# A change to a kernel

A Trainium2 kernel in raw Bass. Each change is traced through the code before it is run; then its result is given, and at the end why.

## The inputs

The reference program's inputs, by name, type and shape:

~~~text
x: float32 [16, 512, 256]
adj: float32 [16, 512, 512]
L0_gnn_W1: float32 [256, 256]
L0_gnn_b1: float32 [256]
L0_gnn_W2: float32 [256, 256]
L0_gnn_b2: float32 [256]
L0_gnn_W3: float32 [256, 256]
L0_gnn_b3: float32 [256]
L1_gnn_Wq: float32 [256, 256]
L1_gnn_bq: float32 [256]
L1_gnn_Wk: float32 [256, 256]
L1_gnn_bk: float32 [256]
L1_gnn_Wv: float32 [256, 256]
L1_gnn_bv: float32 [256]
L1_gnn_Wo: float32 [256, 256]
L1_gnn_bo: float32 [256]
~~~

## The kernel

This version passes the check below.

~~~python
from contextlib import ExitStack
import numpy as np
import concourse.bass as bass
from concourse import mybir
F32 = mybir.dt.float32
F32R = mybir.dt.float32r
ALU = mybir.AluOpType
ACT = mybir.ActivationFunctionType
P = 128
HEADS = 8
EPS = 1e-5
ADJ_T, AX, H1, S2, H2, S3, OUT3, X_T, K0, Q0, V, K1, Q1 = 0, 4, 6, 8, 10, 12, 14, 16, 18, 19, 20, 22, 23
JOBS = 24
JOB_BANKS = 3
PARTS = [2 if j in (AX, AX + 1, H2, H2 + 1, OUT3, OUT3 + 1) else 1 for j in range(JOBS)]
PLAN = {
    0: [(0, 0), (1, 0)], 1: [(2, 0), (3, 0)],
    2: [(AX, 0)], 3: [(AX, 1)], 4: [(AX + 1, 0)], 6: [(AX + 1, 1)],
    7: [(H1, 0)], 8: [(H1 + 1, 0)],
    10: [(S2, 0)], 11: [(S2 + 1, 0)],
    12: [(H2, 0)], 14: [(H2, 1)], 15: [(H2 + 1, 0)], 16: [(H2 + 1, 1)],
    18: [(S3, 0)], 19: [(S3 + 1, 0)],
    20: [(OUT3, 0)], 21: [(OUT3, 1)], 22: [(OUT3 + 1, 0)], 23: [(OUT3 + 1, 1)],
    25: [(X_T, 0), (X_T + 1, 0)],
    26: [(K0, 0)], 27: [(Q0, 0)], 28: [(V, 0)], 29: [(V + 1, 0)], 30: [(K1, 0)], 31: [(Q1, 0)],
}
assert [x for i in sorted(PLAN) for x in PLAN[i]] == [(j, k) for j in range(JOBS) for k in range(PARTS[j])]
RELU_JOBS = (H1, H1 + 1, H2, H2 + 1)
VECTOR_ONLY = (OUT3, OUT3 + 1, V, V + 1)
SCALAR_JOBS = [j for j in range(JOBS) if j not in VECTOR_ONLY]
EXP_LAG, TRANSPOSE_LAG = 1, 4
RINV_LAG, PV_LAG, CTX_LAG, WO_LAG, Y2_LAG, STATS2_LAG, NORM2_LAG = 6, 9, 9, 10, 11, 11, 12
STATS1_LAG, NORM1_LAG = 0, 1
DRAIN_SLOTS = NORM2_LAG - 3
def gcn_attention_kernel(nc, x, adj, W1, b1, W2, b2, W3, b3, Wq, bq, Wk, bk, Wv, bv, Wo, bo, out):
    B, N, F = x.shape
    NT, FC = N // P, F // P
    DH = F // HEADS
    GROUP = P // DH
    GROUPS = HEADS // GROUP
    SLOTS = HEADS * NT
    STEPS = SLOTS // GROUP
    TERMS = P // DH
    assert (NT, FC, DH, GROUP, GROUPS, TERMS) == (4, 2, 32, 4, 2, 4)
    SCORE_SCALE = 2.0 * DH ** -0.5
    STACK_DMAS = 2 * TERMS
    ACT_COPIES = 3
    x_v = x.rearrange("b (t p) f -> b p t f", p=P)
    adj_v = adj.rearrange("b (t p) m -> b p t m", p=P)
    out_v = out.rearrange("b (t p) f -> b p t f", p=P)
    with ExitStack() as ctx:
        def sb(name, shape, dt=F32):
            return ctx.enter_context(nc.sbuf_tensor(name, shape, dt))
        def sem(name):
            return ctx.enter_context(nc.semaphore(name))
        ident = sb("ident", [P, P])
        adj_in = sb("adj_in", [P, NT, N])
        mask = sb("mask", [P, NT, N])
        adjT = [sb(f"adjT_{k}", [P, NT, N], F32R) for k in "hl"]
        x_in = sb("x_in", [P, NT, F])
        xs = [sb(f"xs_{k}", [P, NT * F], F32R) for k in "hl"]
        xb = sb("xb", [P, NT, F])
        prod = [sb(f"prod_{k}", [P, NT * F], F32R) for k in "hl"]
        hid = sb("hid", [P, FC, N])
        hids = [sb(f"hids_{k}", [P, FC, N], F32R) for k in "hl"]
        y1 = sb("y1", [P, 2, 2, F])
        xn = sb("xn", [P, NT, F])
        res = sb("res", [P, NT, F])
        qk = {t: [sb(f"{t}_{k}", [P, GROUPS, N], F32R) for k in "hl"] for t in "qk"}
        stack = {t: sb(f"{t}_stack", [P, HEADS, N], F32R) for t in "qk"}
        v_new = sb("v_new", [P, NT, F])
        v_use = sb("v_use", [P, NT, F])
        masked = sb("masked", [P, 2, N])
        probs = sb("probs", [P, 4, N])
        probsT = sb("probsT", [P, 2, GROUP, N])
        ctxT = sb("ctxT", [P, GROUPS, NT, P])
        rinvT = sb("rinvT", [P, P])
        y2 = sb("y2", [P, 2, F])
        out_sb = sb("out_sb", [P, 2, F])
        w_gcn = [sb(f"w_gcn_{k}", [P, 3, FC, F], F32R) for k in "hl"]
        w_qkv = [sb(f"w_qkv_{k}", [P, 3, FC, F], F32R) for k in "hl"]
        w_o = sb("w_o", [P, FC, F])
        b_cols = sb("b_cols", [P, 4, FC])
        b_rows = sb("b_rows", [P, 3, F])
        rowmax = sb("rowmax", [P, GROUP])
        shift = sb("shift", [P, GROUP])
        rowsum = sb("rowsum", [P, 2, GROUP])
        rinv = sb("rinv", [P, 2, GROUP])
        rinv_wide = sb("rinv_wide", [P, P])
        stats1 = sb("stats1", [P, 2, 2, 6])
        mv1 = sb("mv1", [P, 2, 2, 2])
        ve1 = sb("ve1", [P, 2, 2])
        rstd1 = sb("rstd1", [P, 2, 2])
        stats2 = sb("stats2", [P, 2, 6])
        mv2 = sb("mv2", [P, 2, 2])
        ve2 = sb("ve2", [P, 2, 1])
        rstd2 = sb("rstd2", [P, 2, 1])
        minus_half = sb("minus_half", [P, 2])
        staged = probsT[:, :, :, :].rearrange("p a h n -> p (a h n)")[:, 0:7 * FC * F]\
            .rearrange("p (w c f) -> p w c f", w=7, c=FC)
        b_staged = masked[0:2 * FC, :, 0:P]
        b_by_feature = masked[0:2 * FC, 0, P:2 * P]
        def ps(name):
            return ctx.enter_context(nc.psum_tensor(name, [P, N], F32))
        score_ps = [ps("score0"), ps("score1")]
        turn_ps = [ps("turn0"), ps("turn1")]
        ctx_ps = ps("ctx_ps")
        ctx_acc, rinv_ps, wo_ps = ctx_ps[:, 0:P], ctx_ps[:, P:2 * P], ctx_ps[:, 2 * P:2 * P + F]
        job_ps = [ps(f"job{k}") for k in range(JOB_BANKS)]
        w_loaded = sem("w_loaded")
        ident_zero, ident_ready = sem("ident_zero"), sem("ident_ready")
        b_ordered = sem("b_ordered")
        w_turned, w_hi, w_ready = sem("w_turned"), sem("w_hi"), sem("w_ready")
        x_loaded, adj_loaded = sem("x_loaded"), sem("adj_loaded")
        mask_loaded = [sem(f"mask_loaded{t}") for t in range(NT)]
        stack_ready = [sem(f"stack_ready{g}") for g in range(GROUPS)]
        v_ready = [sem(f"v_ready{g}") for g in range(GROUPS)]
        out_stored = [sem(f"out_stored{k}") for k in range(2)]
        x_hi, x_lo, xb_ready, res_ready = sem("x_hi"), sem("x_lo"), sem("xb_ready"), sem("res_ready")
        job_made, job_hi, job_done = sem("job_made"), sem("job_hi"), sem("job_done")
        hid_hi = sem("hid_hi")
        stats1_ready, mv1_ready = sem("stats1_ready"), sem("mv1_ready")
        ve1_ready, rstd1_ready, xn_ready = sem("ve1_ready"), sem("rstd1_ready"), sem("xn_ready")
        scores_made, masked_ready, shift_ready = sem("scores_made"), sem("masked_ready"), sem("shift_ready")
        probs_ready, turned = sem("probs_ready"), sem("turned")
        copied_act, copied_dve = sem("copied_act"), sem("copied_dve")
        rinv_raw, rinv_ready, pv_made, rinvT_ready, ctx_ready = (
            sem("rinv_raw"), sem("rinv_ready"), sem("pv_made"), sem("rinvT_ready"), sem("ctx_ready"))
        wo_made, y2_ready, stats2_ready, mv2_ready = (
            sem("wo_made"), sem("y2_ready"), sem("stats2_ready"), sem("mv2_ready"))
        ve2_ready, rstd2_ready, out_ready = sem("ve2_ready"), sem("rstd2_ready"), sem("out_ready")
        def exists(graph):
            b, off = graph
            return not isinstance(b, int) or 0 <= b + off < B
        def due(graph, per_graph, count):
            b, off = graph
            n = b * per_graph + (off * per_graph + count)
            return None if isinstance(n, int) and n <= 0 else n
        def held(eng, value):
            return eng.to_reg(value) if value is not None and not isinstance(value, int) else value
        def ago(b, slot, lag):
            return ((b, 0), slot - lag) if slot >= lag else ((b, -1), slot - lag + SLOTS)
        def iterations(eng, iteration, last_looped):
            iteration(-1)
            iteration(0)
            with eng.Fori(1, last_looped + 1) as b:
                iteration(b)
            for b in range(last_looped + 1, B):
                iteration(b)
            iteration(B)
        def slots(b):
            return range(DRAIN_SLOTS if isinstance(b, int) and b == B else SLOTS)
        def jobs_in(slot):
            return [j for j, part in PLAN.get(slot, []) if part == PARTS[j] - 1]
        def scalar_count(j):
            return sum(k <= j for k in SCALAR_JOBS)
        def act_copies(slot):
            return ACT_COPIES * (slot // GROUP) + min(slot % GROUP, ACT_COPIES)
        def split_target(j):
            if j < AX:
                return [t[:, j, :] for t in adjT]
            if j < H1:
                return [t[:, (j - AX) * N:(j - AX + 1) * N] for t in prod]
            if S2 <= j < H2:
                return [t[:, (j - S2) * N:(j - S2 + 1) * N] for t in prod]
            if S3 <= j < OUT3:
                return [t[:, (j - S3) * N:(j - S3 + 1) * N] for t in prod]
            if X_T <= j < K0:
                return [t[:, (j - X_T) * N:(j - X_T + 1) * N] for t in xs]
            raise ValueError(j)
        block = ctx.enter_context(nc.Block())
        @block.sync
        def _(sp):
            for n, w in enumerate((W1, W2, W3, Wq, Wk, Wv, Wo)):
                sp.dma_start(staged[:, n, :, :], w.rearrange("(c p) f -> p c f", p=P)).then_inc(w_loaded, 16)
            sp.dma_start(x_in[:], x_v[0]).then_inc(x_loaded, 16)
            sp.dma_start(adj_in[:], adj_v[0]).then_inc(adj_loaded, 16)
            for n, v in enumerate((b1, b2, bq, bk)):
                sp.dma_start(b_staged[FC * (n % 2):FC * (n % 2 + 1), n // 2, :], v.rearrange("(c p) -> c p", p=P)).then_inc(w_loaded, 16)
            for n, v in enumerate((b3, bv, bo)):
                sp.dma_start(b_rows[:, n, :], v.partition_broadcast(P)).then_inc(w_loaded, 16)
            def load_inputs(b):
                graph = (b, 2)
                if not exists(graph):
                    return
                n = held(sp, due((b, 1), JOBS, ADJ_T + NT))
                sp.wait_ge(ident_ready, 1)
                sp.wait_ge(job_made, n)
                sp.dma_start(adj_in[:], adj_v[b + 2]).then_inc(adj_loaded, 16)
                n = held(sp, due((b, 1), NT, NT))
                sp.wait_ge(ident_ready, 1)
                sp.wait_ge(xb_ready, n)
                sp.dma_start(x_in[:], x_v[b + 2]).then_inc(x_loaded, 16)
            def load_mask(b, t):
                if exists((b, 1)):
                    if (n := held(sp, due((b, 0), SLOTS, SLOTS - (NT - 1 - t) * GROUP))) is not None:
                        sp.wait_ge(ident_ready, 1)
                        sp.wait_ge(masked_ready, n)
                    sp.dma_start(mask[:, t, :], adj_v[b + 1, :, t, :]).then_inc(mask_loaded[t], 16)
            def stack_group(b, g, t):
                if exists((b, 1)):
                    n = held(sp, due((b, 1), JOBS, {"k": (K0, K1), "q": (Q0, Q1)}[t][g] + 1))
                    sp.wait_ge(ident_ready, 1)
                    sp.wait_ge(job_done, n)
                    if (n := held(sp, due((b, 0), SLOTS, SLOTS // GROUPS * (g + 1)))) is not None:
                        sp.wait_ge(ident_ready, 1)
                        sp.wait_ge(scores_made, n)
                    for term in range(TERMS):
                        part = qk[t][term % 2 if t == "q" else term // 2]
                        sp.dma_start(
                            stack[t][DH * term:DH * (term + 1), GROUP * g:GROUP * (g + 1), :].bitcast(F32),
                            part[:, g, :].bitcast(F32)).then_inc(stack_ready[g], 16)
            def copy_v(b, g):
                if exists((b, 1)):
                    n = held(sp, due((b, 1), JOBS, V + 2))
                    sp.wait_ge(ident_ready, 1)
                    sp.wait_ge(job_done, n)
                    if (n := held(sp, due((b, 0), STEPS, NT * (g + 1)))) is not None:
                        sp.wait_ge(ident_ready, 1)
                        sp.wait_ge(pv_made, n)
                    cols = slice(g * P, (g + 1) * P)
                    sp.dma_start(v_use[:, :, cols], v_new[:, :, cols]).then_inc(v_ready[g], 16)
            def store(graph, t):
                if exists(graph):
                    b, off = graph
                    n = held(sp, due(graph, NT, t + 1))
                    sp.wait_ge(ident_ready, 1)
                    sp.wait_ge(out_ready, n)
                    sp.dma_start(out_v[b + off, :, t, :], out_sb[:, t % 2, :]).then_inc(out_stored[t % 2], 16)
            def iteration(b):
                load_mask_of_previous = not isinstance(b, int) or b >= 0
                if load_mask_of_previous:
                    stack_group(b - 1, 1, "k")
                    store((b, -1), 1)
                    stack_group(b - 1, 1, "q")
                    load_mask(b - 1, NT - 1)
                    store((b, -1), 2)
                load_first = not isinstance(b, int) or b >= -1
                if load_first:
                    load_inputs(b)
                if load_mask_of_previous:
                    copy_v(b - 1, 1)
                    store((b, -1), 3)
                if isinstance(b, int) and b == B:
                    return
                load_mask(b, 0)
                store((b, 0), 0)
                load_mask(b, 1)
                stack_group(b, 0, "k")
                stack_group(b, 0, "q")
                copy_v(b, 0)
                load_mask(b, 2)
            iterations(sp, iteration, B - 3)
            for k in range(2):
                n = held(sp, due((B - 1, 0), 16 * NT // 2, 16 * NT // 2))
                sp.wait_ge(ident_ready, 1)
                sp.wait_ge(out_stored[k], n)
        @block.tensor
        def _(pe):
            def three(dst, lhs, rhs, chunks, part=0, parts=1, sources=None):
                for c in range(chunks // parts * part, chunks // parts * (part + 1)):
                    if sources is not None:
                        graph, of_chunk = sources
                        pe.wait_ge(job_done, due(graph, JOBS, of_chunk[c] + 1))
                    for i, j in ((0, 0), (0, 1), (1, 0)):
                        last = pe.matmul(dst, lhs(i, c), rhs(j, c), start=(c == 0 and i + j == 0),
                                         stop=(c == chunks - 1 and i == 1))
                return last
            x_part = [t[:].rearrange("p (t f) -> p t f", t=NT) for t in xs]
            xT_part = [t[:].rearrange("p (c n) -> p c n", c=FC) for t in xs]
            axT_part = [t[:].rearrange("p (c n) -> p c n", c=FC) for t in prod]
            sup_part = [t[:].rearrange("p (t f) -> p t f", t=NT) for t in prod]
            pe.wait_ge(w_loaded, 16 * 14)
            pe.wait_ge(ident_ready, 1)
            for n, bank in enumerate((*job_ps, score_ps[0])):
                for e in range(FC):
                    for c in range(FC):
                        last = pe.transpose(bank[:, (FC * e + c) * P:(FC * e + c + 1) * P],
                                            staged[:, 3 + n, c, e * P:(e + 1) * P], ident[:])
                last.then_inc(w_turned, 1)
            pe.transpose(score_ps[1][:, 0:2 * FC], b_staged[:, 0, :], ident[0:2 * FC, 0:2 * FC])
            pe.wait_ge(b_ordered, 1)
            pe.transpose(score_ps[1][:, 2 * FC:4 * FC], b_by_feature,
                         ident[0:2 * FC, 0:2 * FC]).then_inc(w_turned, 1)
            def job(b, j, part):
                graph = (b, 1)
                if not exists(graph):
                    return
                bank = job_ps[j % JOB_BANKS]
                if part == 0 and (n := due(graph, JOBS, j - JOB_BANKS + 1)) is not None:
                    pe.wait_ge(job_done, n)
                if j == ADJ_T:
                    pe.wait_ge(adj_loaded, due(graph, 16, 16))
                by_chunk = {AX: (0, 1, 2, 3), H1: (AX, AX + 1), S2: (H1, H1 + 1), H2: (S2, S2, S2 + 1, S2 + 1),
                            S3: (H2, H2 + 1), OUT3: (S3, S3, S3 + 1, S3 + 1), K0: (X_T, X_T + 1)}.get(j)
                sources = None if by_chunk is None else (graph, by_chunk)
                if j < AX:
                    for t in range(NT):
                        last = pe.transpose(bank[:, t * P:(t + 1) * P],
                                            adj_in[:, t, j * P:(j + 1) * P], ident[:])
                elif j < H1:
                    if j == AX and part == 0:
                        pe.wait_ge(x_hi, due(graph, 1, 1))
                        pe.wait_ge(x_lo, due(graph, NT, NT))
                    f = j - AX
                    last = three(bank[:], lambda i, m: x_part[i][:, m, f * P:(f + 1) * P],
                                 lambda i, m: adjT[i][:, m, :], NT, part, PARTS[j], sources)
                elif j < S2:
                    f = j - H1
                    last = three(bank[:], lambda i, c: w_gcn[i][:, 0, c, f * P:(f + 1) * P],
                                 lambda i, c: axT_part[i][:, c, :], FC, sources=sources)
                elif j < H2 or S3 <= j < OUT3:
                    layer = 1 if j < H2 else 2
                    for t in range(2):
                        n = 2 * (j - (S2 if j < H2 else S3)) + t
                        last = three(bank[:, t * F:(t + 1) * F],
                                     lambda i, c: hids[i][:, c, n * P:(n + 1) * P],
                                     lambda i, c: w_gcn[i][:, layer, c, :], FC, sources=sources)
                elif j < S3:
                    f = j - H2
                    last = three(bank[:], lambda i, m: sup_part[i][:, m, f * P:(f + 1) * P],
                                 lambda i, m: adjT[i][:, m, :], NT, part, PARTS[j], sources)
                elif j < X_T:
                    n = 2 * (j - OUT3) + part
                    last = three(bank[:, part * F:(part + 1) * F],
                                 lambda i, m: adjT[i][:, m, n * P:(n + 1) * P],
                                 lambda i, m: sup_part[i][:, m, :], NT, sources=sources)
                elif j < K0:
                    if j == X_T:
                        pe.wait_ge(xn_ready, due(graph, NT, NT))
                    for t in range(NT):
                        last = pe.transpose(bank[:, t * P:(t + 1) * P],
                                            xn[:, t, (j - X_T) * P:(j - X_T + 1) * P], ident[:])
                elif j in (V, V + 1):
                    for t in range(2):
                        n = 2 * (j - V) + t
                        last = three(bank[:, t * F:(t + 1) * F],
                                     lambda i, c: xT_part[i][:, c, n * P:(n + 1) * P],
                                     lambda i, c: w_qkv[i][:, 2, c, :], FC)
                else:
                    g = 0 if j < V else 1
                    w = 0 if j in (Q0, Q1) else 1
                    last = three(bank[:], lambda i, c: w_qkv[i][:, w, c, g * P:(g + 1) * P],
                                 lambda i, c: xT_part[i][:, c, :], FC, sources=sources)
                if part == PARTS[j] - 1:
                    last.then_inc(job_made, 1)
            def scores(b, i):
                graph = (b, 0)
                if not exists(graph):
                    return
                step, h = divmod(i, GROUP)
                g, t = divmod(step, NT)
                if i % (SLOTS // GROUPS) == 0:
                    pe.wait_ge(stack_ready[g], due(graph, 16 * STACK_DMAS, 16 * STACK_DMAS))
                if (n := due(graph, SLOTS, i - 1)) is not None:
                    pe.wait_ge(masked_ready, n)
                head = GROUP * g + h
                pe.matmul(score_ps[i % 2][:], stack["q"][:, head, t * P:(t + 1) * P],
                          stack["k"][:, head, :], start=True, stop=True).then_inc(scores_made, 1)
            def turn(b, i):
                graph, k = ago(b, i, TRANSPOSE_LAG)
                if not exists(graph):
                    return
                pe.wait_ge(probs_ready, due(graph, SLOTS, k + 1))
                if (k - 2) % GROUP < ACT_COPIES:
                    if (n := due(graph, ACT_COPIES * STEPS, act_copies(k - 1))) is not None:
                        pe.wait_ge(copied_act, n)
                else:
                    if (n := due(graph, STEPS, (k - 1) // GROUP)) is not None:
                        pe.wait_ge(copied_dve, n)
                for c in range(NT):
                    last = pe.transpose(turn_ps[k % 2][:, c * P:(c + 1) * P],
                                        probs[:, k % 4, c * P:(c + 1) * P], ident[:])
                last.then_inc(turned, 1)
            def context(b, i):
                if (i - PV_LAG) % GROUP:
                    return
                graph, k = ago(b, i, PV_LAG)
                if not exists(graph):
                    return
                step = k // GROUP
                g, t = divmod(step, NT)
                pe.wait_ge(copied_act, due(graph, ACT_COPIES * STEPS, ACT_COPIES * (step + 1)))
                pe.wait_ge(copied_dve, due(graph, STEPS, step + 1))
                if t == 0:
                    pe.wait_ge(v_ready[g], due(graph, 16, 16))
                if (n := due(graph, STEPS, step)) is not None:
                    pe.wait_ge(ctx_ready, n)
                if (n := due(graph, NT, max(step - NT, 0))) is not None:
                    pe.wait_ge(y2_ready, n)
                for c in range(NT):
                    for h in range(GROUP):
                        col = g * P + DH * h
                        pe.matmul(ctx_acc[DH * h:DH * (h + 1), :], v_use[:, c, col:col + DH],
                                  probsT[:, step % 2, h, c * P:(c + 1) * P],
                                  start=(c == 0), stop=(c == NT - 1), tile_position=(0, DH * h))
                pe.wait_ge(rinv_ready, due(graph, STEPS, step + 1))
                pe.transpose(rinv_ps, rinv_wide[:], ident[:]).then_inc(pv_made, 1)
            def out_product(b, i):
                if (i - WO_LAG) % GROUP:
                    return
                graph, k = ago(b, i, WO_LAG)
                step = k // GROUP
                g, t = divmod(step, NT)
                if not exists(graph) or g != GROUPS - 1:
                    return
                pe.wait_ge(ctx_ready, due(graph, STEPS, step + 1))
                for e in range(FC):
                    last = pe.matmul(wo_ps, ctxT[:, e, t, :], w_o[:, e, :], start=(e == 0), stop=(e == FC - 1))
                last.then_inc(wo_made, 1)
            def iteration(b):
                for i in slots(b):
                    scores(b, i)
                    turn(b, i)
                    context(b, i)
                    for j, part in PLAN.get(i, []):
                        job(b, j, part)
                    out_product(b, i)
            pe.wait_ge(w_ready, 9)
            iterations(pe, iteration, B - 2)
        @block.scalar
        def _(act):
            def copy_turned(b, i):
                graph, k = ago(b, i, TRANSPOSE_LAG)
                step, h = divmod(k, GROUP)
                if not exists(graph) or h >= ACT_COPIES:
                    return
                act.wait_ge(turned, due(graph, SLOTS, k + 1))
                if (n := due(graph, STEPS, step - 1)) is not None:
                    act.wait_ge(pv_made, n)
                act.activation(probsT[:, step % 2, h, :], turn_ps[k % 2][:], ACT.Copy).then_inc(copied_act, 1)
            def exponentials(b, i):
                graph, k = ago(b, i, EXP_LAG)
                if not exists(graph):
                    return
                step, h = divmod(k, GROUP)
                act.wait_ge(shift_ready, due(graph, SLOTS, k + 1))
                if (n := due(graph, SLOTS, k - 3)) is not None:
                    act.wait_ge(turned, n)
                if h == 0 and (n := due(graph, STEPS, step - 1)) is not None:
                    act.wait_ge(rinv_raw, n)
                act.activation(probs[:, k % 4, :], masked[:, k % 2, :], ACT.Exp, bias=shift[:, h:h + 1],
                               scale=SCORE_SCALE, accum_out=rowsum[:, step % 2, h:h + 1]).then_inc(probs_ready, 1)
            def job(b, j):
                graph = (b, 1)
                if not exists(graph) or j in VECTOR_ONLY:
                    return
                bank = job_ps[j % JOB_BANKS][:]
                act.wait_ge(job_made, due(graph, JOBS, j + 1))
                if j in RELU_JOBS:
                    layer, f = (0, j - H1) if j < S2 else (1, j - H2)
                    if (n := due(graph, JOBS, S2 if layer else H2 + 2 - JOBS)) is not None:
                        act.wait_ge(job_done, n)
                    act.activation(hid[:, f, :], bank, ACT.Relu, bias=b_cols[:, layer, f:f + 1]).then_inc(job_hi, 1)
                elif j in (K0, Q0, K1, Q1):
                    g = 0 if j < V else 1
                    t = "q" if j in (Q0, Q1) else "k"
                    if (n := due(graph, 16 * STACK_DMAS, 0)) is not None:
                        act.wait_ge(stack_ready[g], n)
                    act.activation(qk[t][0][:, g, :], bank, ACT.Identity,
                                   bias=b_cols[:, 2 + (t == "k"), g:g + 1]).then_inc(job_hi, 1)
                else:
                    act.activation(split_target(j)[0], bank, ACT.Copy).then_inc(job_hi, 1)
            def iteration(b):
                for i in slots(b):
                    copy_turned(b, i)
                    exponentials(b, i)
                    for j in jobs_in(i):
                        job(b, j)
            act.wait_ge(w_ready, 9)
            iterations(act, iteration, B - 2)
        @block.vector
        def _(dve):
            dve.wait_ge(w_loaded, 16 * 14)
            dve.tensor_copy(b_by_feature.rearrange("n (d h) -> n d h", h=GROUP),
                            b_staged[:, 1, :].rearrange("n (h d) -> n d h", h=GROUP)).then_inc(b_ordered, 1)
            dve.tensor_copy(w_gcn[0][:], staged[:, 0:3, :, :]).then_inc(w_hi, 1)
            dve.wait_ge(w_hi, 1)
            dve.tensor_tensor(w_gcn[1][:], staged[:, 0:3, :, :], w_gcn[0][:].bitcast(F32),
                              ALU.subtract).then_inc(w_ready, 1)
            for n, bank in enumerate((*job_ps, score_ps[0])):
                turned_w = bank[:].rearrange("p (e f) -> p e f", e=FC)
                dve.wait_ge(w_turned, n + 1)
                for e in range(FC if n < 3 else 0):
                    split = "(g h d) -> g d h" if n < 2 else "(g h d) -> g h d"
                    hi, lo = (w_qkv[i][:, n, e, :].rearrange("p (g a b) -> p g a b", g=GROUPS,
                                                             a=DH if n < 2 else GROUP) for i in range(2))
                    src = turned_w[:, e, :].rearrange(f"p {split}".replace("-> ", "-> p "), g=GROUPS, h=GROUP)
                    dve.tensor_copy(hi, src).then_inc(w_hi, 1)
                    dve.wait_ge(w_hi, FC * n + e + 2)
                    dve.tensor_tensor(lo, src, hi.bitcast(F32), ALU.subtract).then_inc(w_ready, 1)
                if n == 3:
                    dve.tensor_copy(w_o[:], turned_w).then_inc(w_ready, 1)
            dve.wait_ge(w_turned, 5)
            dve.tensor_copy(b_cols[:].rearrange("p n c -> p (n c)"), score_ps[1][:, 0:4 * FC]).then_inc(w_ready, 1)
            def mask_scores(b, i):
                graph = (b, 0)
                if not exists(graph):
                    return
                t = i // GROUP % NT
                made = held(dve, due(graph, SLOTS, i + 1))
                used = held(dve, due(graph, SLOTS, i - 1))
                loaded = held(dve, due(graph, 16, 16))
                dve.wait_ge(ident_ready, 1)
                dve.wait_ge(scores_made, made)
                if used is not None:
                    dve.wait_ge(probs_ready, used)
                if i % GROUP == 0 and i < SLOTS // GROUPS:
                    dve.wait_ge(mask_loaded[t], loaded)
                dve.tensor_tensor_reduce(masked[:, i % 2, :], score_ps[i % 2][:], mask[:, t, :], 1.0,
                                         float(np.finfo(np.float32).min), ALU.mult, ALU.max,
                                         rowmax[:, i % GROUP:i % GROUP + 1]).then_inc(masked_ready, 1)
            def copy_turned(b, i):
                graph, k = ago(b, i, TRANSPOSE_LAG)
                step, h = divmod(k, GROUP)
                if not exists(graph) or h < ACT_COPIES:
                    return
                dve.wait_ge(turned, due(graph, SLOTS, k + 1))
                if (n := due(graph, STEPS, step - 1)) is not None:
                    dve.wait_ge(pv_made, n)
                dve.tensor_copy(probsT[:, step % 2, h, :], turn_ps[k % 2][:]).then_inc(copied_dve, 1)
            def reciprocals(b, i):
                if (i - RINV_LAG) % GROUP:
                    return
                graph, k = ago(b, i, RINV_LAG)
                if not exists(graph):
                    return
                step = k // GROUP
                dve.wait_ge(probs_ready, due(graph, SLOTS, GROUP * (step + 1)))
                dve.reciprocal(rinv[:, step % 2, :], rowsum[:, step % 2, :]).then_inc(rinv_raw, 1)
                dve.wait_ge(rinv_raw, due(graph, STEPS, step + 1))
                if (n := due(graph, STEPS, step)) is not None:
                    dve.wait_ge(pv_made, n)
                dve.tensor_copy(rinv_wide[:].rearrange("p (h d) -> p h d", h=GROUP),
                                rinv[:, step % 2, :].unsqueeze(2).to_broadcast([P, GROUP, DH]))\
                    .then_inc(rinv_ready, 1)
            def normalise_context(b, i):
                if (i - CTX_LAG) % GROUP:
                    return
                graph, k = ago(b, i, CTX_LAG)
                if not exists(graph):
                    return
                step = k // GROUP
                g, t = divmod(step, NT)
                dve.wait_ge(pv_made, due(graph, STEPS, step + 1))
                dve.tensor_copy(rinvT[:], rinv_ps).then_inc(rinvT_ready, 1)
                dve.wait_ge(rinvT_ready, due(graph, STEPS, step + 1))
                dve.tensor_tensor(ctxT[:, g, t, :], ctx_acc, rinvT[:], ALU.mult).then_inc(ctx_ready, 1)
            def residual2(b, i):
                if (i - Y2_LAG) % GROUP:
                    return
                graph, k = ago(b, i, Y2_LAG)
                g, t = divmod(k // GROUP, NT)
                if not exists(graph) or g != GROUPS - 1:
                    return
                dve.wait_ge(wo_made, due(graph, NT, t + 1))
                dve.wait_ge(res_ready, due(graph, NT, NT))
                dve.tensor_tensor(y2[:, t % 2, :], wo_ps, res[:, t, :], ALU.add).then_inc(y2_ready, 1)
            def moments2(b, i):
                if (i - STATS2_LAG) % GROUP:
                    return
                graph, k = ago(b, i, STATS2_LAG)
                g, t = divmod(k // GROUP, NT)
                if not exists(graph) or g != GROUPS - 1:
                    return
                dve.wait_ge(y2_ready, due(graph, NT, t + 1))
                dve.bn_stats(stats2[:, t % 2, :], y2[:, t % 2, :]).then_inc(stats2_ready, 1)
                n = held(dve, due(graph, NT, t + 1))
                dve.wait_ge(ident_ready, 1)
                dve.wait_ge(stats2_ready, n)
                dve.bn_aggr(mv2[:, t % 2, :], stats2[:, t % 2, :]).then_inc(mv2_ready, 1)
            def normalise2(b, i):
                if (i - NORM2_LAG) % GROUP:
                    return
                graph, k = ago(b, i, NORM2_LAG)
                g, t = divmod(k // GROUP, NT)
                if not exists(graph) or g != GROUPS - 1:
                    return
                dve.wait_ge(rstd2_ready, due(graph, NT, t + 1))
                if (n := due(graph, 16 * NT // 2, 16 * (t // 2))) is not None:
                    dve.wait_ge(out_stored[t % 2], n)
                dve.tensor_scalar(out_sb[:, t % 2, :], y2[:, t % 2, :], mv2[:, t % 2, 0:1], rstd2[:, t % 2, 0:1],
                                  ALU.subtract, ALU.mult).then_inc(out_ready, 1)
            def split_x(b):
                graph = (b, 1)
                if exists(graph):
                    dve.wait_ge(x_loaded, due(graph, 16, 16))
                    if (n := due(graph, JOBS, 0)) is not None:
                        dve.wait_ge(job_made, n)
                    dve.tensor_copy(xs[0][:], x_in[:].rearrange("p t f -> p (t f)")).then_inc(x_hi, 1)
            def job(b, j):
                graph = (b, 1)
                if not exists(graph):
                    return
                bank = job_ps[j % JOB_BANKS][:]
                if j in VECTOR_ONLY:
                    dve.wait_ge(job_made, due(graph, JOBS, j + 1))
                else:
                    dve.wait_ge(job_hi, due(graph, len(SCALAR_JOBS), scalar_count(j)))
                if j in RELU_JOBS:
                    f = j - (H1 if j < S2 else H2)
                    order = (H1, H1 + 1, H2, H2 + 1).index(j)
                    dve.tensor_copy(hids[0][:, f, :], hid[:, f, :]).then_inc(hid_hi, 1)
                    dve.wait_ge(hid_hi, due(graph, len(RELU_JOBS), order + 1))
                    dve.tensor_tensor(hids[1][:, f, :], hid[:, f, :], hids[0][:, f, :].bitcast(F32),
                                      ALU.subtract).then_inc(job_done, 1)
                elif j in (K0, Q0, K1, Q1):
                    g = 0 if j < V else 1
                    t = "q" if j in (Q0, Q1) else "k"
                    dve.scalar_tensor_tensor(out=qk[t][1][:, g, :], in0=bank,
                                             scalar=b_cols[:, 2 + (t == "k"), g:g + 1],
                                             in1=qk[t][0][:, g, :].bitcast(F32),
                                             op0=ALU.add, op1=ALU.subtract).then_inc(job_done, 1)
                elif j in (V, V + 1):
                    for g in range(GROUPS):
                        if (n := due(graph, 16, 0)) is not None:
                            dve.wait_ge(v_ready[g], n)
                    n = 2 * (j - V)
                    dve.tensor_tensor(v_new[:, n:n + 2, :], bank.rearrange("p (t f) -> p t f", t=2),
                                      b_rows[:, 1:2, :].to_broadcast([P, 2, F]), ALU.add).then_inc(job_done, 1)
                elif j in (OUT3, OUT3 + 1):
                    a = j - OUT3
                    dve.wait_ge(xb_ready, due(graph, NT, 2 * a + 2))
                    dve.tensor_tensor(y1[:, a, :, :], bank.rearrange("p (t f) -> p t f", t=2),
                                      xb[:, 2 * a:2 * a + 2, :], ALU.add).then_inc(job_done, 1)
                else:
                    hi, lo = split_target(j)
                    dve.tensor_tensor(lo, bank, hi.bitcast(F32), ALU.subtract).then_inc(job_done, 1)
            def moments1(b, a):
                graph = (b, 1)
                if exists(graph):
                    dve.wait_ge(job_done, due(graph, JOBS, OUT3 + a + 1))
                    for t in range(2):
                        dve.bn_stats(stats1[:, a, t, :], y1[:, a, t, :]).then_inc(stats1_ready, 1)
                    for t in range(2):
                        n = held(dve, due(graph, NT, 2 * a + t + 1))
                        dve.wait_ge(ident_ready, 1)
                        dve.wait_ge(stats1_ready, n)
                        dve.bn_aggr(mv1[:, a, t, :], stats1[:, a, t, :]).then_inc(mv1_ready, 1)
            def normalise1(b, a):
                graph = (b, 1)
                if not exists(graph):
                    return
                dve.wait_ge(rstd1_ready, due(graph, 2, a + 1))
                if (n := due(graph, NT, 0)) is not None:
                    dve.wait_ge(res_ready, n)
                for t in range(2):
                    dve.tensor_scalar(xn[:, 2 * a + t, :], y1[:, a, t, :], mv1[:, a, t, 0:1],
                                      rstd1[:, a, t:t + 1], ALU.subtract, ALU.mult).then_inc(xn_ready, 1)
            def iteration(b):
                for i in slots(b):
                    mask_scores(b, i)
                    if i == 0:
                        split_x(b)
                    copy_turned(b, i)
                    reciprocals(b, i)
                    normalise_context(b, i)
                    residual2(b, i)
                    for j in jobs_in(i):
                        job(b, j)
                    for a in range(2):
                        if OUT3 + a in jobs_in(i - STATS1_LAG):
                            moments1(b, a)
                        if OUT3 + a in jobs_in(i - NORM1_LAG):
                            normalise1(b, a)
                    moments2(b, i)
                    normalise2(b, i)
            iterations(dve, iteration, B - 2)
        @block.gpsimd
        def _(pool):
            pool.memset(ident[:], 0.0).then_inc(ident_zero, 1)
            pool.memset(minus_half[:], -0.5).then_inc(ident_zero, 1)
            pool.wait_ge(ident_zero, 2)
            pool.affine_select(out=ident[:], in_=ident[:], compare_op=ALU.not_equal, fill=1.0, base=0,
                               pattern=[[-1, P]], channel_multiplier=1).then_inc(ident_ready, 1)
            def shifts(b, i):
                graph = (b, 0)
                if exists(graph):
                    h = i % GROUP
                    n = held(pool, due(graph, SLOTS, i + 1))
                    pool.wait_ge(ident_ready, 1)
                    pool.wait_ge(masked_ready, n)
                    pool.tensor_scalar(shift[:, h:h + 1], rowmax[:, h:h + 1], -SCORE_SCALE, None,
                                       ALU.mult).then_inc(shift_ready, 1)
            def lo_of_x(b, t):
                graph = (b, 1)
                if exists(graph):
                    pool.wait_ge(x_hi, due(graph, 1, 1))
                    cols = slice(t * F, (t + 1) * F)
                    pool.tensor_tensor(xs[1][:, cols], x_in[:, t, :], xs[0][:, cols].bitcast(F32),
                                       ALU.subtract).then_inc(x_lo, 1)
            def x_with_bias(b, t):
                graph = (b, 1)
                if exists(graph):
                    if (n := due(graph, JOBS, OUT3 + 2 - JOBS)) is not None:
                        pool.wait_ge(job_done, n)
                    pool.tensor_tensor(xb[:, t, :], x_in[:, t, :], b_rows[:, 0, :], ALU.add).then_inc(xb_ready, 1)
            def residual(b, t):
                graph = (b, 0)
                if exists(graph):
                    pool.wait_ge(xn_ready, due(graph, NT, NT))
                    if (n := due(graph, NT, 0)) is not None:
                        pool.wait_ge(y2_ready, n)
                    pool.tensor_tensor(res[:, t, :], xn[:, t, :], b_rows[:, 2, :], ALU.add).then_inc(res_ready, 1)
            def rstd_1(b, a):
                graph = (b, 1)
                if exists(graph):
                    n = held(pool, due(graph, NT, 2 * a + 2))
                    pool.wait_ge(ident_ready, 1)
                    pool.wait_ge(mv1_ready, n)
                    pool.tensor_scalar(ve1[:, a, :], mv1[:, a, :, 1], EPS, None, ALU.add).then_inc(ve1_ready, 1)
                    pool.wait_ge(ve1_ready, due(graph, 2, a + 1))
                    pool.tensor_tensor(rstd1[:, a, :], ve1[:, a, :], minus_half[:], ALU.pow).then_inc(rstd1_ready, 1)
            def rstd_2(b, i):
                if (i - STATS2_LAG) % GROUP:
                    return
                graph, k = ago(b, i, STATS2_LAG)
                g, t = divmod(k // GROUP, NT)
                if not exists(graph) or g != GROUPS - 1:
                    return
                n = held(pool, due(graph, NT, t + 1))
                pool.wait_ge(ident_ready, 1)
                pool.wait_ge(mv2_ready, n)
                pool.tensor_scalar(ve2[:, t % 2, :], mv2[:, t % 2, 1:2], EPS, None, ALU.add).then_inc(ve2_ready, 1)
                pool.wait_ge(ve2_ready, due(graph, NT, t + 1))
                pool.tensor_tensor(rstd2[:, t % 2, :], ve2[:, t % 2, :], minus_half[:, 0:1],
                                   ALU.pow).then_inc(rstd2_ready, 1)
            def iteration(b):
                for i in slots(b):
                    shifts(b, i)
                    rstd_2(b, i)
                    if i < 2:
                        lo_of_x(b, 2 * i)
                        lo_of_x(b, 2 * i + 1)
                    elif 4 <= i < 8:
                        x_with_bias(b, i - 4)
                    elif 9 <= i < 13:
                        residual(b, i - 9)
                    for a in range(2):
                        if OUT3 + a in jobs_in(i - STATS1_LAG):
                            rstd_1(b, a)
            pool.wait_ge(w_loaded, 16 * 14)
            iterations(pool, iteration, B - 2)
_INS = ["x", "adj", "L0_gnn_W1", "L0_gnn_b1", "L0_gnn_W2", "L0_gnn_b2", "L0_gnn_W3", "L0_gnn_b3",
        "L1_gnn_Wq", "L1_gnn_bq", "L1_gnn_Wk", "L1_gnn_bk", "L1_gnn_Wv", "L1_gnn_bv", "L1_gnn_Wo", "L1_gnn_bo"]
def kernel(**inputs):
    import concourse.bacc as _bacc
    from concourse.bass_utils import run_bass_kernel_spmd as _run
    nc = _bacc.Bacc("TRN2", target_bir_lowering=False, num_devices=1)
    arrays, args = {}, []
    for name in _INS:
        a = np.ascontiguousarray(inputs[name])
        arrays[f"in_{name}"] = a
        args.append(nc.dram_tensor(f"in_{name}", a.shape, mybir.dt.from_np(a.dtype), kind="ExternalInput").ap())
    out = nc.dram_tensor("out", inputs["x"].shape, F32, kind="ExternalOutput").ap()
    gcn_attention_kernel(nc, *args, out)
    r = _run(nc, [arrays], core_ids=[0])
    return r.results[0]["out"]
~~~

## The check

Each version is built for the chip and then run in the instruction-level simulator with its race detector on. The run must end, and the outputs must be finite and agree with the reference within bounds. A version can fail by a data race, a semaphore race, a deadlock, NaN or inf, wrong values, a read of memory that it has not written, or a refusal by the build. The simulator fills memory that was never written with NaN and refuses most reads of bytes that still belong to an earlier tile.

## Change 1, to the kernel above

~~~diff
--- before.py
+++ after.py
@@ -9,10 +9,11 @@
 P = 128
 HEADS = 8
 EPS = 1e-5
-ADJ_T, AX, H1, S2, H2, S3, OUT3, X_T, K0, Q0, V, K1, Q1 = 0, 4, 6, 8, 10, 12, 14, 16, 18, 19, 20, 22, 23
-JOBS = 24
+ADJ_T, AX, H1, S2, H2, S3, OUT3, X_T, K0, Q0, V, K1, Q1 = 0, 4, 6, 8, 10, 12, 14, 18, 20, 21, 22, 24, 25
+JOBS = 26
 JOB_BANKS = 3
-PARTS = [2 if j in (AX, AX + 1, H2, H2 + 1, OUT3, OUT3 + 1) else 1 for j in range(JOBS)]
+BANK = [j % JOB_BANKS for j in range(JOBS)]
+PARTS = [2 if j in (AX, AX + 1, H2, H2 + 1) else 1 for j in range(JOBS)]
 PLAN = {
     0: [(0, 0), (1, 0)], 1: [(2, 0), (3, 0)],
     2: [(AX, 0)], 3: [(AX, 1)], 4: [(AX + 1, 0)], 6: [(AX + 1, 1)],
@@ -20,17 +21,17 @@
     10: [(S2, 0)], 11: [(S2 + 1, 0)],
     12: [(H2, 0)], 14: [(H2, 1)], 15: [(H2 + 1, 0)], 16: [(H2 + 1, 1)],
     18: [(S3, 0)], 19: [(S3 + 1, 0)],
-    20: [(OUT3, 0)], 21: [(OUT3, 1)], 22: [(OUT3 + 1, 0)], 23: [(OUT3 + 1, 1)],
+    20: [(OUT3, 0)], 21: [(OUT3 + 1, 0)], 22: [(OUT3 + 2, 0)], 23: [(OUT3 + 3, 0)],
     25: [(X_T, 0), (X_T + 1, 0)],
     26: [(K0, 0)], 27: [(Q0, 0)], 28: [(V, 0)], 29: [(V + 1, 0)], 30: [(K1, 0)], 31: [(Q1, 0)],
 }
 assert [x for i in sorted(PLAN) for x in PLAN[i]] == [(j, k) for j in range(JOBS) for k in range(PARTS[j])]
 RELU_JOBS = (H1, H1 + 1, H2, H2 + 1)
-VECTOR_ONLY = (OUT3, OUT3 + 1, V, V + 1)
+VECTOR_ONLY = (*range(OUT3, X_T), V, V + 1)
 SCALAR_JOBS = [j for j in range(JOBS) if j not in VECTOR_ONLY]
 EXP_LAG, TRANSPOSE_LAG = 1, 4
 RINV_LAG, PV_LAG, CTX_LAG, WO_LAG, Y2_LAG, STATS2_LAG, NORM2_LAG = 6, 9, 9, 10, 11, 11, 12
-STATS1_LAG, NORM1_LAG = 0, 1
+NORM1_LAG = 1
 DRAIN_SLOTS = NORM2_LAG - 3
 def gcn_attention_kernel(nc, x, adj, W1, b1, W2, b2, W3, b3, Wq, bq, Wk, bk, Wv, bv, Wo, bo, out):
     B, N, F = x.shape
@@ -152,6 +153,8 @@
             return range(DRAIN_SLOTS if isinstance(b, int) and b == B else SLOTS)
         def jobs_in(slot):
             return [j for j, part in PLAN.get(slot, []) if part == PARTS[j] - 1]
+        def last_in_bank(j):
+            return max(k if k < j else k - JOBS for k in range(JOBS) if k != j and BANK[k] == BANK[j])
         def scalar_count(j):
             return sum(k <= j for k in SCALAR_JOBS)
         def act_copies(slot):
@@ -244,12 +247,12 @@
                 if isinstance(b, int) and b == B:
                     return
                 load_mask(b, 0)
-                store((b, 0), 0)
                 load_mask(b, 1)
                 stack_group(b, 0, "k")
                 stack_group(b, 0, "q")
+                load_mask(b, 2)
+                store((b, 0), 0)
                 copy_v(b, 0)
-                load_mask(b, 2)
             iterations(sp, iteration, B - 3)
             for k in range(2):
                 n = held(sp, due((B - 1, 0), 16 * NT // 2, 16 * NT // 2))
@@ -286,8 +289,8 @@
                 graph = (b, 1)
                 if not exists(graph):
                     return
-                bank = job_ps[j % JOB_BANKS]
-                if part == 0 and (n := due(graph, JOBS, j - JOB_BANKS + 1)) is not None:
+                bank = job_ps[BANK[j]]
+                if part == 0 and (n := due(graph, JOBS, last_in_bank(j) + 1)) is not None:
                     pe.wait_ge(job_done, n)
                 if j == ADJ_T:
                     pe.wait_ge(adj_loaded, due(graph, 16, 16))
@@ -321,8 +324,8 @@
                     last = three(bank[:], lambda i, m: sup_part[i][:, m, f * P:(f + 1) * P],
                                  lambda i, m: adjT[i][:, m, :], NT, part, PARTS[j], sources)
                 elif j < X_T:
-                    n = 2 * (j - OUT3) + part
-                    last = three(bank[:, part * F:(part + 1) * F],
+                    n = j - OUT3
+                    last = three(bank[:, 0:F],
                                  lambda i, m: adjT[i][:, m, n * P:(n + 1) * P],
                                  lambda i, m: sup_part[i][:, m, :], NT, sources=sources)
                 elif j < K0:
@@ -445,7 +448,7 @@
                 graph = (b, 1)
                 if not exists(graph) or j in VECTOR_ONLY:
                     return
-                bank = job_ps[j % JOB_BANKS][:]
+                bank = job_ps[BANK[j]][:]
                 act.wait_ge(job_made, due(graph, JOBS, j + 1))
                 if j in RELU_JOBS:
                     layer, f = (0, j - H1) if j < S2 else (1, j - H2)
@@ -592,7 +595,7 @@
                 graph = (b, 1)
                 if not exists(graph):
                     return
-                bank = job_ps[j % JOB_BANKS][:]
+                bank = job_ps[BANK[j]][:]
                 if j in VECTOR_ONLY:
                     dve.wait_ge(job_made, due(graph, JOBS, j + 1))
                 else:
@@ -618,25 +621,24 @@
                     n = 2 * (j - V)
                     dve.tensor_tensor(v_new[:, n:n + 2, :], bank.rearrange("p (t f) -> p t f", t=2),
                                       b_rows[:, 1:2, :].to_broadcast([P, 2, F]), ALU.add).then_inc(job_done, 1)
-                elif j in (OUT3, OUT3 + 1):
-                    a = j - OUT3
-                    dve.wait_ge(xb_ready, due(graph, NT, 2 * a + 2))
-                    dve.tensor_tensor(y1[:, a, :, :], bank.rearrange("p (t f) -> p t f", t=2),
-                                      xb[:, 2 * a:2 * a + 2, :], ALU.add).then_inc(job_done, 1)
                 else:
                     hi, lo = split_target(j)
                     dve.tensor_tensor(lo, bank, hi.bitcast(F32), ALU.subtract).then_inc(job_done, 1)
-            def moments1(b, a):
-                graph = (b, 1)
-                if exists(graph):
-                    dve.wait_ge(job_done, due(graph, JOBS, OUT3 + a + 1))
-                    for t in range(2):
-                        dve.bn_stats(stats1[:, a, t, :], y1[:, a, t, :]).then_inc(stats1_ready, 1)
-                    for t in range(2):
-                        n = held(dve, due(graph, NT, 2 * a + t + 1))
-                        dve.wait_ge(ident_ready, 1)
-                        dve.wait_ge(stats1_ready, n)
-                        dve.bn_aggr(mv1[:, a, t, :], stats1[:, a, t, :]).then_inc(mv1_ready, 1)
+            def residual1(b, t):
+                graph = (b, 1)
+                if not exists(graph):
+                    return
+                a, k = divmod(t, 2)
+                dve.wait_ge(job_made, due(graph, JOBS, OUT3 + t + 1))
+                dve.wait_ge(xb_ready, due(graph, NT, t + 1))
+                dve.tensor_tensor(y1[:, a, k, :], job_ps[BANK[OUT3 + t]][:, 0:F], xb[:, t, :],
+                                  ALU.add).then_inc(job_done, 1)
+                dve.wait_ge(job_done, due(graph, JOBS, OUT3 + t + 1))
+                dve.bn_stats(stats1[:, a, k, :], y1[:, a, k, :]).then_inc(stats1_ready, 1)
+                n = held(dve, due(graph, NT, t + 1))
+                dve.wait_ge(ident_ready, 1)
+                dve.wait_ge(stats1_ready, n)
+                dve.bn_aggr(mv1[:, a, k, :], stats1[:, a, k, :]).then_inc(mv1_ready, 1)
             def normalise1(b, a):
                 graph = (b, 1)
                 if not exists(graph):
@@ -652,17 +654,19 @@
                     mask_scores(b, i)
                     if i == 0:
                         split_x(b)
+                    for a in range(2):
+                        if OUT3 + 2 * a + 1 in jobs_in(i - NORM1_LAG):
+                            normalise1(b, a)
+                    for j in jobs_in(i):
+                        if OUT3 <= j < X_T:
+                            residual1(b, j - OUT3)
                     copy_turned(b, i)
                     reciprocals(b, i)
                     normalise_context(b, i)
                     residual2(b, i)
                     for j in jobs_in(i):
-                        job(b, j)
-                    for a in range(2):
-                        if OUT3 + a in jobs_in(i - STATS1_LAG):
-                            moments1(b, a)
-                        if OUT3 + a in jobs_in(i - NORM1_LAG):
-                            normalise1(b, a)
+                        if not OUT3 <= j < X_T:
+                            job(b, j)
                     moments2(b, i)
                     normalise2(b, i)
             iterations(dve, iteration, B - 2)
@@ -692,7 +696,7 @@
             def x_with_bias(b, t):
                 graph = (b, 1)
                 if exists(graph):
-                    if (n := due(graph, JOBS, OUT3 + 2 - JOBS)) is not None:
+                    if (n := due(graph, JOBS, X_T - JOBS)) is not None:
                         pool.wait_ge(job_done, n)
                     pool.tensor_tensor(xb[:, t, :], x_in[:, t, :], b_rows[:, 0, :], ALU.add).then_inc(xb_ready, 1)
             def residual(b, t):
@@ -737,7 +741,7 @@
                     elif 9 <= i < 13:
                         residual(b, i - 9)
                     for a in range(2):
-                        if OUT3 + a in jobs_in(i - STATS1_LAG):
+                        if OUT3 + 2 * a + 1 in jobs_in(i):
                             rstd_1(b, a)
             pool.wait_ge(w_loaded, 16 * 14)
             iterations(pool, iteration, B - 2)
~~~

### Trace

1. Hunks in order.
- Constants: OUT3 becomes four one-part jobs 14..17, X_T 18-19, K0 20, Q0 21, V 22-23, K1 24, Q1 25; JOBS 26; BANK list added; STATS1_LAG dropped.
- PLAN and VECTOR_ONLY: slots 20..23 hold jobs 14..17.
- `last_in_bank`: new wait count on `job_done`.
- Sync: `store((b, 0), 0)` and `copy_v(b, 0)` move after `load_mask(b, 2)`.
- PE: bank lookup, bank-free wait, OUT3 matmuls into columns 0:F.
- ACT and DVE: bank lookup.
- DVE: `residual1` replaces the OUT3 branch and `moments1`; it and `normalise1` move earlier in the slot.
- Pool: `x_with_bias` waits for X_T - JOBS; `rstd_1` fires on job OUT3+2a+1.

2. Does the PLAN assert hold? Two-part jobs are 4, 5, 10 and 11, each with parts 0 and 1 listed. Slots 20..23 give 14..17 with part 0, slot 25 gives 18 and 19, and slots 26..31 give 20, 21, 22, 23, 24, 25. The sequence is complete, and no remaining line reads STATS1_LAG.

3. 26 is not a multiple of 3, so can a bank be reused too early at the graph boundary? Bank 0 holds 0,3,...,24, bank 1 holds 1,...,25, bank 2 holds 2,...,23.
- `last_in_bank(0)` = 24-26 = -2, so the wait count is -1, or 26b+25 for graph b+1: the previous K1 is done.
- Job 1: 25-26 = -1, count 0, or 26b+26: Q1 done.
- Job 2: 23-26 = -3, count -2: V+1 done.
- Middle: job 17 gives 14, count 15; job 18 gives 15, count 16; job 19 gives 16, count 17.
- First graph, b=-1: job 0 yields -1 and `due` returns None; job 3 yields 1.

Each is the true previous occupant. These counts need `job_done` to rise in job order. DVE alone raises it, slot by slot; slots 20..23 hold only OUT3 jobs, so splitting them into an earlier loop does not reorder jobs.

4. Do the tighter waits of jobs 0 and 1 close a cycle? PE slot 0 waits for Q1, which DVE completes in slot 31 of the previous iteration. There DVE first needs scores 31, turned 28 (PE slot 31) and wo_made for t=1 (PE slot 30). Q1's `job_hi` comes from ACT slot 31, whose inputs are PE slot 31 and `stack_ready[1]` of the previous graph. All lie before PE slot 0.

5. The four OUT3 groups: `three(bank[:, 0:F], ...)` with n = 0..3 covers adjT columns n*128. Each job has its own bank occupancy, so one start clears that bank and no other group is open there. `sources` is looked up only at j == 14, which waits for S3 and S3+1 done. Jobs 15..17 follow on PE's queue, whose sequencer has passed those waits, so prod and adjT are written.

6. `residual1`, t=0: `dve.wait_ge(job_made, ... OUT3 + t + 1)` is 15, counting from the graph, then `xb_ready` 1. It reads `job_ps[2][:, 0:F]` and xb[:,0,:], both [P,256], with one PSUM input, a legal form. y1 gets a `job_done` increment, and the next line waits for 15 before `bn_stats`. The Trainium skill says VectorE's pipeline flush alone does not make a same-engine read after write safe; this wait covers it. Likewise `stats1_ready` is waited to t+1 before `bn_aggr`. For t=3 the counts are 18, 4 and 4. Nothing else raises `stats1_ready`, so the removed pairwise order loses no wait.

7. Moved ahead of `copy_turned`, `reciprocals`, `normalise_context` and `residual2`, does `residual1` block on PE work that needs those later DVE instructions? PE in slot i runs scores, turn and context before the job.
- scores(21): masked_ready 20, from DVE slot 19.
- turn(21): k=17, probs_ready 18 (ACT slot 18); the turn bank's previous copy was k=15, h=3, by DVE in slot 19.
- context(21): step 3, last DVE copy k=15 in slot 19, ctx_ready 3 from slot 17, rinv_ready 4 from slot 18. y2_ready needs max(3-4,0)=0 for this graph, thus the previous graph's.

Slots 20, 22 and 23 have no context. PE's `out_product` follows the job and waits for ctx_ready of slot 21 while in slot 22. No cycle.

8. `normalise1` runs at DVE slot 22 (a=0) and 24 (a=1). It waits `rstd1_ready` a+1, from Pool slots 21 and 23. Pool slot 21 first needs masked_ready 22, written at the head of DVE slot 21, then mv1_ready 2, from `residual1(1)` in that slot. Pool slot 23 needs masked_ready 24 and mv1_ready 4, from DVE slot 23. All precede the waiting slot. X_T in PE slot 25 needs xn_ready 4, from DVE slot 24: satisfied.

9. Overwrites across graphs. xb: Pool waits for `X_T - JOBS` = -8, so 18 jobs of the previous graph are done, covering all four xb reads. mv1: Pool's reads precede `rstd1_ready`, which DVE waited for before normalising and before the next graph. rstd1: Pool's rewrite waits on mv1_ready increments issued by DVE a graph later; ScalarE and VectorE queues are strict FIFO per the Trainium skill. FIFO issue alone is not completion, but xn_ready, waited on by PE's X_T job, whose results return to DVE through job_hi, closes the read of rstd1, y1 and mv1. xn itself: `res_ready` is waited for, and X_T's transposes finished before that job_hi.

10. Sync order. `load_mask(b, 2)` waits masked_ready 28 (slot 27). Store t=0 waits out_ready 1, from DVE slot 28. `copy_v(b, 0)` waits V+2 done (slot 29) and pv_made 4 (PE slot 21). Does slot 28 or 29 need that copy? `normalise2` waits on older stores; job V waits for v_ready of the preceding graph, whose copies were issued already. The new v_ready is first needed at context slot 9 of the next iteration. At b=-1 the store does not exist and the mask count is -4, so None. Each DMA keeps its own wait, so moving it drops no guard, and `out_stored` still rises by one store at a time.

11. Other index uses: SCALAR_JOBS has 26-6 = 20 entries, `scalar_count` agreeing between ACT and DVE. V, K and Q branches use names throughout; `split_target` bounds stay valid, with OUT3 jobs never reaching it. No tensor or semaphore is added.

12. Weighing: no fault was found. The riskiest new access is job bank reuse at the graph boundary, closed by `due(graph, JOBS, last_in_bank(j) + 1)`; second is the early `residual1`, closed by every PE dependency lying in an earlier DVE slot. The forecast is a pass.

Verdict before the run: it passes the check (chance of passing: 91 in 100).

### Result

The version passed the check.

## Why change 1 passed

A near version failed with a data race:

~~~text
PsumBankConflict: PSUM bank conflict (core 0): DVE READ(job2) and the earlier PE WRITE(job2) both use PSUM bank 7, partitions 0-31, and nothing orders them: the earlier instruction is PE instruction #166 and engine DVE is only synchronized with PE instructions through #154.
Prior Instruction I-653 :  PE Matmult out=[dt.float32@job2_set+256:[[512, 128], [1, 256]]] in=[dt.float32r@prod_h_set+768:[[1024, 128], [1, 256]], dt.float32r@adjT_l_set+1664:[[2048, 128], [1, 128]]] start_tensor_calc=False stop_tensor_calc=True tile_size=(128, 128) tile_position=(0, 0)  update:S[job_made]++1
[cut]
~~~

From that version to this one (the hunks that bear on the fault; 6 others are left out):

~~~diff
--- before.py
+++ after.py
@@ -10,8 +10,9 @@
 HEADS = 8
 EPS = 1e-5
-ADJ_T, AX, H1, S2, H2, S3, OUT3, X_T, K0, Q0, V, K1, Q1 = 0, 4, 6, 8, 10, 12, 14, 16, 18, 19, 20, 22, 23
-JOBS = 24
+ADJ_T, AX, H1, S2, H2, S3, OUT3, X_T, K0, Q0, V, K1, Q1 = 0, 4, 6, 8, 10, 12, 14, 18, 20, 21, 22, 24, 25
+JOBS = 26
 JOB_BANKS = 3
-PARTS = [2 if j in (AX, AX + 1, H2, H2 + 1, OUT3, OUT3 + 1) else 1 for j in range(JOBS)]
+BANK = [j % JOB_BANKS for j in range(JOBS)]
+PARTS = [2 if j in (AX, AX + 1, H2, H2 + 1) else 1 for j in range(JOBS)]
 PLAN = {
     0: [(0, 0), (1, 0)], 1: [(2, 0), (3, 0)],
@@ -21,5 +22,5 @@
     12: [(H2, 0)], 14: [(H2, 1)], 15: [(H2 + 1, 0)], 16: [(H2 + 1, 1)],
     18: [(S3, 0)], 19: [(S3 + 1, 0)],
-    20: [(OUT3, 0)], 21: [(OUT3, 1)], 22: [(OUT3 + 1, 0)], 23: [(OUT3 + 1, 1)],
+    20: [(OUT3, 0)], 21: [(OUT3 + 1, 0)], 22: [(OUT3 + 2, 0)], 23: [(OUT3 + 3, 0)],
     25: [(X_T, 0), (X_T + 1, 0)],
     26: [(K0, 0)], 27: [(Q0, 0)], 28: [(V, 0)], 29: [(V + 1, 0)], 30: [(K1, 0)], 31: [(Q1, 0)],
@@ -119,5 +120,4 @@
         x_hi, x_lo, xb_ready, res_ready = sem("x_hi"), sem("x_lo"), sem("xb_ready"), sem("res_ready")
         job_made, job_hi, job_done = sem("job_made"), sem("job_hi"), sem("job_done")
-        half_made, half_done = sem("half_made"), sem("half_done")
         hid_hi = sem("hid_hi")
         stats1_ready, mv1_ready = sem("stats1_ready"), sem("mv1_ready")
@@ -288,6 +290,6 @@
                 if not exists(graph):
                     return
-                bank = job_ps[j % JOB_BANKS]
-                if part == 0 and (n := due(graph, JOBS, j - JOB_BANKS + 1)) is not None:
+                bank = job_ps[BANK[j]]
+                if part == 0 and (n := due(graph, JOBS, last_in_bank(j) + 1)) is not None:
                     pe.wait_ge(job_done, n)
                 if j == ADJ_T:
@@ -323,6 +325,6 @@
                                  lambda i, m: adjT[i][:, m, :], NT, part, PARTS[j], sources)
                 elif j < X_T:
-                    n = 2 * (j - OUT3) + part
-                    last = three(bank[:, part * F:(part + 1) * F],
+                    n = j - OUT3
+                    last = three(bank[:, 0:F],
                                  lambda i, m: adjT[i][:, m, n * P:(n + 1) * P],
                                  lambda i, m: sup_part[i][:, m, :], NT, sources=sources)
@@ -346,6 +348,4 @@
                 if part == PARTS[j] - 1:
                     last.then_inc(job_made, 1)
-                elif j in (OUT3, OUT3 + 1):
-                    last.then_inc(half_made, 1)
             def scores(b, i):
                 graph = (b, 0)
@@ -625,23 +625,19 @@
                     hi, lo = split_target(j)
                     dve.tensor_tensor(lo, bank, hi.bitcast(F32), ALU.subtract).then_inc(job_done, 1)
-            def residual1(b, a, t):
-                graph = (b, 1)
-                if not exists(graph):
-                    return
-                dve.wait_ge(xb_ready, due(graph, NT, 2 * a + t + 1))
-                half = job_ps[(OUT3 + a) % JOB_BANKS][:, t * F:(t + 1) * F]
-                if t == 0:
-                    dve.wait_ge(half_made, due(graph, 2, a + 1))
-                    dve.tensor_tensor(y1[:, a, t, :], half, xb[:, 2 * a + t, :], ALU.add).then_inc(half_done, 1)
-                    dve.wait_ge(half_done, due(graph, 2, a + 1))
-                else:
-                    dve.wait_ge(job_made, due(graph, JOBS, OUT3 + a + 1))
-                    dve.tensor_tensor(y1[:, a, t, :], half, xb[:, 2 * a + t, :], ALU.add).then_inc(job_done, 1)
-                    dve.wait_ge(job_done, due(graph, JOBS, OUT3 + a + 1))
-                dve.bn_stats(stats1[:, a, t, :], y1[:, a, t, :]).then_inc(stats1_ready, 1)
-                n = held(dve, due(graph, NT, 2 * a + t + 1))
+            def residual1(b, t):
+                graph = (b, 1)
+                if not exists(graph):
+                    return
+                a, k = divmod(t, 2)
+                dve.wait_ge(job_made, due(graph, JOBS, OUT3 + t + 1))
+                dve.wait_ge(xb_ready, due(graph, NT, t + 1))
+                dve.tensor_tensor(y1[:, a, k, :], job_ps[BANK[OUT3 + t]][:, 0:F], xb[:, t, :],
+                                  ALU.add).then_inc(job_done, 1)
+                dve.wait_ge(job_done, due(graph, JOBS, OUT3 + t + 1))
+                dve.bn_stats(stats1[:, a, k, :], y1[:, a, k, :]).then_inc(stats1_ready, 1)
+                n = held(dve, due(graph, NT, t + 1))
                 dve.wait_ge(ident_ready, 1)
                 dve.wait_ge(stats1_ready, n)
-                dve.bn_aggr(mv1[:, a, t, :], stats1[:, a, t, :]).then_inc(mv1_ready, 1)
+                dve.bn_aggr(mv1[:, a, k, :], stats1[:, a, k, :]).then_inc(mv1_ready, 1)
             def normalise1(b, a):
                 graph = (b, 1)
@@ -660,9 +656,9 @@
                         split_x(b)
                     for a in range(2):
-                        if OUT3 + a in jobs_in(i - NORM1_LAG):
+                        if OUT3 + 2 * a + 1 in jobs_in(i - NORM1_LAG):
                             normalise1(b, a)
-                    for j, part in PLAN.get(i, []):
+                    for j in jobs_in(i):
                         if OUT3 <= j < X_T:
-                            residual1(b, j - OUT3, part)
+                            residual1(b, j - OUT3)
                     copy_turned(b, i)
                     reciprocals(b, i)
~~~

It could most easily have broken where VectorE reads an OUT3 result while TensorE is still writing the same PSUM bank. `BANK = [j % JOB_BANKS for j in range(JOBS)]` puts jobs 14, 15, 16, 17 in banks 2, 0, 1, 2, each a one-part job. `residual1` waits `job_made` OUT3 + t + 1, raised by the job's last matmul, so no later write of that job remains. The next writer of job2, job 17, waits `job_done` 15 through `last_in_bank(j) + 1`, that is, until the y1 add of job 14 is done.

The near version kept two parts in one bank. Its DVE waited only `half_made`, then read columns 0:F while part 1 wrote from column 256. The message names that write: `job2_set+256`, `update:S[job_made]++1`, PE #166, with DVE synchronized only through #154. The gap of 12 is part 1's matmuls, NT × 3, so the read is the t == 0 half: the other half's read waits `job_made`, which #166 raises.

The deciding rule is in the message and in the Trainium skill's PSUM page: two engines must be ordered by bank and quadrant, even for disjoint columns. The original kernel read both halves after `job_made`.

On a chip. No chip run of this version is shown, and a pass in the simulator leaves that open.

The trace in hindsight. The forecast was right. Steps 5 and 6 decided it: one occupancy per job, and a read only after `job_made` 15 for t = 0.

Step 7 is false in "waits for ctx_ready of slot 21 while in slot 22". At slot 22 `out_product` has k = 12, step 3, g = 0, and returns because `g != GROUPS - 1`, so it waits for nothing. Its conclusion of no cycle stands.

The pass settles, in the simulator, the bank counts of step 3, the boundary waits of step 4 and the reordered sync queue of step 10.

When a PSUM result is split so that VectorE can start on one half early, check that the halves lie in different banks or different quadrants, that the read waits for the last matmul into the bank, or that the later matmuls into the bank wait until the read is done; disjoint columns of one bank and quadrant do not separate the two engines.
